# A change to a kernel

A Trainium2 kernel in raw Bass. Each change is traced through the code before it is run; then its result is given, and at the end why.

## The inputs

The reference program's inputs, by name, type and shape:

~~~text
x: float32 [16, 128, 512]
ctx_2048: float32 [16, 128, 512]
L0_xattn_w: float32 [512]
L0_xattn_u: float32 [512]
L0_ffn_gate_w: float32 [8, 512]
L0_ffn_expert_gate_w: float32 [8, 256, 512]
L0_ffn_expert_up_w: float32 [8, 256, 512]
L0_ffn_expert_down_w: float32 [8, 512, 256]
L0_ffn_shared_gate_w: float32 [1024, 512]
L0_ffn_shared_up_w: float32 [1024, 512]
L0_ffn_shared_down_w: float32 [512, 1024]
L0_ffn_shared_expert_gate_w: float32 [1, 512]
~~~

## The kernel

This version passes the check below. Parts that the changes do not touch are left out, as marked.

~~~python
from contextlib import ExitStack
import concourse.bass as bass
from concourse import mybir
F32, F16, I32, U32 = mybir.dt.float32, mybir.dt.float16, mybir.dt.int32, mybir.dt.uint32
ALU, ACT, AX = mybir.AluOpType, mybir.ActivationFunctionType, mybir.AxisListType
ds = bass.ds
P = 128
B, T, H = 16, 128, 512
E, IE, IS, TOPK = 8, 256, 1024, 2
HC = H // P
IC = IE // P
SU = IS // IE
# ... lines 13 to 19 stand in the diff
XS = 1024.0
EPS = 1e-5
# ... lines 22 to 25 left out
WKV0 = E * UW
SH0 = WKV0 + 4 * 2 * H
# ... lines 28 to 36 stand in the diff
def span(ap, start, n):
    return ap[:, start:start + n] if isinstance(start, int) else ap[:, ds(start, n)]
def rows(dram, t):
    return dram[t * P:(t + 1) * P, :] if isinstance(t, int) else dram[ds(t * P, P), :]
# ... lines 41 to 48 stand in the diff
        turn(i, j=i - LAG, se=i - LAG, he=i - (LAG + 1), le=i - (LAG + 2))
    turn(LAG + E - 1, j=E - 1, he=E - 2, le=E - 3)
    turn(LAG + E, j=E, le=E - 2)
    with eng.Fori(LAG + E + 1, B - 2) as i:
        turn(i, j=i - LAG)
# ... lines 54 to 62 left out
def build(nc, x, ctx_t, wu, wr, wgu, wd, out):
    ctx = ExitStack()
    with ctx:
        def sb(name, shape, dt=F32):
            return ctx.enter_context(nc.sbuf_tensor(name, shape, dt))
        def bank(name):
# ... lines 69 to 80 stand in the diff
        hb = [sb(f"hb{i}", [P, IE]) for i in range(2)]
        hx = [sb(f"hx{i}", [P, 2 * IE], F16) for i in range(2)]
        junk = sb("junk", [P, GUW // 2], mybir.dt.bfloat16)
        ident, ones, tri = sb("ident", [P, P]), sb("ones", [P, P]), sb("tri", [P, P])
# ... lines 85 to 88 left out
        ssq, ssqe = sb("ssq", [P, 2 * SU]), sb("ssqe", [P, 4])
        scw, scf, sci = sb("scw", [P, 2]), sb("scf", [P, 10]), sb("sci", [P, 9], I32)
# ... lines 91 to 117 stand in the diff
        HT, DN = bank("HT"), bank("DN")
        small_ld, x_ld, c_ld, e_ld = sems("small_ld x_ld c_ld e_ld")
        sh_ld, sh_lo = sems("sh_ld0 sh_ld1 sh_ld2 sh_ld3"), sems("sh_lo0 sh_lo1 sh_lo2 sh_lo3")
        xn_st, out_st, added = sems("xn_st out_st added")
        consts, tables, tables_act = sems("consts tables tables_act")
        stat1, agg1, norm1, k_rdy, k_t, kp1, exps, v1, v2 = sems(
            "stat1 agg1 norm1 k_rdy k_t kp1 exps v1 v2")
        scans, nd, rcp, ymul, y_rdy, y_t, x1_rdy, stat2, agg2, norm2 = sems(
            "scans nd rcp ymul y_rdy y_t x1_rdy stat2 agg2 norm2")
        xn_rdy, xn_t, x_hi, x_lo, logits, lg_rdy, gate_tanh, top, gated = sems(
            "xn_rdy xn_t x_hi x_lo logits lg_rdy gate_tanh top gated")
# ... lines 129 to 136 stand in the diff
        def wkv(t, r, n=1):
            if isinstance(t, int):
                return wall[:, WKV0 + ((t % 2) * 4 + r) * H:WKV0 + ((t % 2) * 4 + r + n) * H]
            return wall[:, ds((t % 2) * (4 * H) + (WKV0 + r * H), n * H)]
        def wkv_chunk(t, r, c):
            off = WKV0 + r * H + c * T
            if isinstance(t, int):
                return wall[:, (t % 2) * 4 * H + off:(t % 2) * 4 * H + off + T]
            return wall[:, ds((t % 2) * (4 * H) + off, T)]
# ... lines 146 to 152 stand in the diff
            return wall16[:, 2 * base + off:2 * base + off + n] if isinstance(base, int) \
                else wall16[:, ds(base * 2 + off, n)]
        def gate_up(base, lo, c, n=1):
            return split(base, lo * GUW + c * 2 * IE, n * 2 * IE)
        def down(base, lo, c, n=1):
# ... lines 158 to 162 left out
        def plain(eng):
            eng.sem_inc(waited, 1)
        block = ctx.enter_context(nc.Block())
        @block.sync
        def _(sp):
            def load_x(t):
                wait_from(sp, out_st, (t - (NB - 1)) * 16)
                plain(sp)
                wait_from(sp, x_ld, t * 16)
                plain(sp)
                sp.dma_start(xrow(t), rows(x, t)).then_inc(x_ld, 16)
            def load_ctx(t):
                wait_from(sp, y_rdy, t - 1)
                plain(sp)
                wait_from(sp, c_ld, t * 16)
                plain(sp)
                sp.dma_start(part(cb, t), rows(ctx_t, t)).then_inc(c_ld, 16)
# ... lines 180 to 186 stand in the diff
                wait_from(sp, out_st, j * 16)
                plain(sp)
                sp.dma_start(rows(out, j), xrow(j)).then_inc(out_st, 16)
            def load_expert(e):
                base = (e + 1) * UW
                wait_from(sp, e_ld, e * 32)
                plain(sp)
                if not (isinstance(e, int) and e < 2):
                    for s in range(SU):
                        sp.wait_ge(sh_lo[s], 1)
                src = (wgu[e], wd[e]) if isinstance(e, int) else tuple(
                    w[ds(e, 1), :, :].rearrange("a p n -> (a p) n") for w in (wgu, wd))
                sp.dma_start(span(wall, base, GUW), src[0]).then_inc(e_ld, 16)
                sp.dma_start(span(wall, base + GUW, DW), src[1]).then_inc(e_ld, 16)
            sp.dma_start(wu_sb[:], wu).then_inc(small_ld, 16)
# ... lines 202 to 211 stand in the diff
                sp.dma_start(span(wall, (4 + s) * UW + GUW, DW), wd[E + s]).then_inc(sh_ld[s], 16)
# ... lines 213 to 221 stand in the diff
                if se is not None and not (isinstance(se, int) and se < 2):
                    load_expert(se)
                if not is_first:
# ... lines 225 to 241 stand in the diff
        @block.gpsimd
# ... lines 243 to 251 stand in the diff
            link(pool.memset(ones[:], 1.0))
            link(pool.memset(ident[:], 0.0))
            link(pool.affine_select(out=ident[:], in_=ident[:], compare_op=ALU.not_equal, fill=1.0,
                                    base=0, pattern=[[-1, P]], channel_multiplier=1))
            link(pool.affine_select(out=tri[:], in_=ones[:], compare_op=ALU.is_gt, fill=0.0,
# ... lines 257 to 268 stand in the diff
                pool.wait_ge(stats_rdy, t + 1)
                wait_from(pool, used, t)
                plain(pool)
                nc.gpsimd.tensor_scalar(nrm[:, k, 0:1], mv[:, k, 1:2], EPS, None, ALU.add).then_inc(steps, 1)
                nc.gpsimd.tensor_scalar(nrm[:, k, 1:2], mv[:, k, 0:1], -1.0, None, ALU.mult).then_inc(steps, 1)
# ... lines 274 to 276 left out
                nc.gpsimd.tensor_tensor(nrm[:, k, 3:4], nrm[:, k, 1:2], nrm[:, k, 2:3], ALU.mult).then_inc(steps, 1)
            def second_product(t):
                pool.wait_ge(c_ld, t * 16 + 16)
                pool.wait_ge(exps, t + 1)
                nc.gpsimd.tensor_tensor(wkv(t, 3), wkv(t, 2), part(cb, t), ALU.mult).then_inc(v2, 1)
            def expert_lo(e, k):
# ... lines 283 to 289 left out
                ins = nc.gpsimd.tensor_tensor(lo, span(wall, raw, GUW // 2), hi, ALU.subtract)
                if k == 2:
                    ins.then_inc(w_lo, 1)
            def scales(k, row):
                base = 0 if isinstance(k, int) and k == 0 else k * SCALE_STEPS + 1
                TS, n = nc.gpsimd.tensor_scalar, 0
                def step(ins, wait=True):
                    nonlocal n
                    n += 1
                    ins.then_inc(scale_step, 1)
                    if wait:
                        pool.wait_ge(scale_step, base + n)
                        plain(pool)
# ... lines 303 to 314 left out
                step(TS(sci[:, 4:9], scf[:, 4:9], float(1 << 23), None, ALU.mult))
# ... lines 316 to 325 stand in the diff
                    norm(i + 1, 0, agg1, norm1, k_rdy)
                second_product(i)
                if le is not None:
                    for k in range(3):
# ... lines 330 to 348 stand in the diff
                    pool.wait_ge(gather[r], (j - r) // GATHERS * 16)
# ... lines 350 to 356 stand in the diff
                pool.indirect_dma_start(xg[r], None, xn_dram, bass.IndirectOffsetOnAxis(ap=idx[r][:, 0:1], axis=0)
                                        ).then_inc(gather[r], 16)
            def add_rows(j, r):
                wait_from(pool, added, j * 16)
                plain(pool)
                pool.tensor_copy(adx[r][:], span(idsi, j, 1)).then_inc(adx_rdy, 1)
# ... lines 363 to 366 left out
                pool.indirect_dma_start(out, bass.IndirectOffsetOnAxis(ap=adx[r][:, 0:1], axis=0), ye[r], None,
                                        compute_op=ALU.add).then_inc(added, 16)
# ... lines 369 to 384 left out
        def _(act):
# ... lines 386 to 390 left out
            nc.scalar.activation(wkvc[:, 6, :], wkvc[:, 5, :], ACT.Exp).then_inc(tables_act, 1)
# ... lines 392 to 399 left out
            def second_norm(t):
                act.wait_ge(norm2, (t + 1) * NORM_STEPS)
# ... lines 402 to 408 stand in the diff
            def both_exps(t):
# ... lines 410 to 414 left out
                nc.scalar.activation(wkv(t, 0), wkv(t, 1), ACT.Exp).then_inc(exps, 1)
            def act_hi(t):
                act.wait_ge(xn_t, t + 1)
                if not isinstance(t, int) or t >= NX:
                    act.wait_ge(gu, (t - NX + 1) * SU)
# ... lines 420 to 459 left out
            def expert_piece(e, k):
# ... lines 461 to 470 left out
                else:
                    act.wait_ge(w_hi, e * 3 + (2 * SU + 2 + k - 3))
                    plain(act)
                    nc.scalar.activation(raw, raw, ACT.Copy, scale=scale(e, S_GU if k < 5 else S_D)).then_inc(w_ws, 1)
            first_norm(0)
# ... lines 476 to 482 stand in the diff
                    if se is not None:
# ... lines 484 to 520 left out
                piece(4)
# ... lines 522 to 529 stand in the diff
                n = SU * j
                unit_hi(n - 1, 1)
                for u in range(SU):
                    unit_tanh(n + u, u % 2, SHARED)
                    beside(u)
                    if u < SU - 1:
                        unit_hi(n + u, u % 2)
            def last_of_mix(u):
# ... lines 538 to 545 left out
                        expert_square(E - 1, k)
# ... lines 547 to 555 stand in the diff
            def gathered_hi(j, r):
                act.wait_ge(g_t, j + 1)
                wait_from(act, gu, N_EXP + j - 1)
                nc.scalar.activation(xe[r][:, 0:H], XT[:], ACT.Copy, scale=XS).then_inc(g_hi, 1)
            def expert_unit(j, r, ahead=True):
                e = act.value_load(span(eidi[0:1, :], j, 1), min_val=0, max_val=E - 1)
                if ahead:
                    gathered_hi(j + 1, 1 - r)
                unit_hi(N_EXP + j - 1, (N_EXP + 1 + r) % 2)
                unit_tanh(N_EXP + j, (N_EXP + r) % 2, e)
            act.wait_ge(rt_pos, 2)
# ... lines 567 to 575 left out
        def _(pe):
# ... lines 577 to 592 left out
            def router(t, sums_before=None):
                pe.wait_ge(x_lo, t + 1)
                if isinstance(t, int) and t == 0:
                    pe.wait_ge(wr_lo, 1)
                wait_from(pe, lg_rdy, t)
                if sums_before is not None:
                    pe.wait_ge(sq_red, sums_before)
                for m in range(3 * HC):
                    c, (xp, wp) = m // 3, HI_LO[m % 3]
                    ins = nc.tensor.matmul(LG[:, 0:RN], span(xt, (t % NX) * (2 * H) + (xp * H + c * P), P),
                                           wr_hl[:, wp, c * RN:(c + 1) * RN], start=m == 0, stop=m == 3 * HC - 1)
                ins.then_inc(logits, 1)
            def sum_squares(k, squares, routed):
                pe.wait_ge(sq, squares)
                wait_from(pe, lg_rdy, routed)
                wait_from(pe, sq_red, k)
                if isinstance(k, int) and k == 1:
                    nc.tensor.matmul(LG[:, 0:2 * SU], ones[:], ssq[:], start=True, stop=True).then_inc(sq_sum, 1)
# ... lines 611 to 616 stand in the diff
                    ins = nc.tensor.matmul(GU[par][:], lhs(xp, c), gate_up(base, wp, c), start=m == 0,
# ... lines 618 to 632 left out
            def unit(n, par, lhs, base, before, between=None):
# ... lines 634 to 642 left out
                products(par, lhs, base, 6, 3 * HC).then_inc(gu, 1)
            def shared_down(j, u):
                return sh_base(u), u == 0, u == SU - 1, j
            def shared_units(j, beside=lambda u: None):
                lhs = lambda xp, c: span(xt, (j % NX) * (2 * H) + (xp * H + c * P), P)
                for u in range(SU):
                    if isinstance(j, int) and j == 0:
                        pe.wait_ge(sh_lo[u], 1)
                    if u >= 2:
                        before = shared_down(j, u - 2)
                    else:
                        before = None if isinstance(j, int) and j == 0 else shared_down(j - 1, SU - 2 + u)
                    unit(SU * j + u, u % 2, lhs, sh_base(u), before)
                    beside(u)
# ... lines 657 to 669 stand in the diff
                        sum_squares(1, 2 * SU + 1, 0)
# ... lines 671 to 679 stand in the diff
                    if not is_last:
                        keys_t(i + 1)
                    y_back(i)
# ... lines 683 to 708 stand in the diff
                wait_from(pe, g_lo, j)
# ... lines 710 to 712 left out
            def expert_unit(j, r, ahead=True):
                base = expert_of(j)
                if isinstance(j, int) and j < 2:
                    before = shared_down(B - 1, SU - 2 + j)
                else:
                    before = (expert_of(j - 2), True, True, j + (B - 2))
                pe.wait_ge(g_lo, j + 1)
                unit(N_EXP + j, r % 2, lambda xp, c: xe[r % 2][:, xp * H + c * P:xp * H + (c + 1) * P], base, before,
                     (lambda: gathered_t(j + 1, (r + 1) % GATHERS)) if ahead else None)
# ... lines 722 to 736 left out
        def _(dve):
            TT, STT = nc.vector.tensor_tensor, nc.vector.scalar_tensor_tensor
# ... lines 739 to 752 left out
            def add_now(t):
# ... lines 754 to 756 left out
                TT(now, now, before, ALU.add).then_inc(nd, 1)
# ... lines 758 to 763 left out
            def quotient(t):
# ... lines 765 to 771 stand in the diff
                                        ALU.mult).then_inc(y_rdy, 1)
# ... lines 773 to 787 left out
            def act_lo(t):
                dve.wait_ge(x_hi, t + 1)
                STT(xt_row(t, 1), XT[:], XS, xt_row(t, 0), ALU.mult, ALU.subtract).then_inc(x_lo, 1)
            def top2_gate(t):
                dve.wait_ge(lg_rdy, t + 1)
                plain(dve)
                nc.vector.max(mx8[:], lgt[:, 0:E]).then_inc(top, 1)
                dve.wait_ge(top, t * TOP_STEPS + 1)
                plain(dve)
                nc.vector.max_index(ix8[:], mx8[:], lgt[:, 0:E]).then_inc(top, 1)
# ... lines 798 to 808 stand in the diff
                    plain(dve)
# ... lines 810 to 816 left out
                ins.then_inc(sq_red, 1)
                dve.wait_ge(sq_red, k + 1)
                TS = nc.vector.tensor_scalar
                TS(sci[:, 0:2], scw[:].bitcast(I32), 23, None, ALU.logical_shift_right).then_inc(exponents, 1)
# ... lines 821 to 824 left out
            def shared_lo(s):
                raw, base = (4 + s) * UW, sh_base(s)
                dve.wait_ge(w_hi, 2 * s + 3)
                STT(gate_up(base, 1, 0, HC), span(wall, raw, GUW), scale(SHARED, S_GU), gate_up(base, 0, 0, HC),
                    ALU.mult, ALU.subtract)
                STT(down(base, 1, 0, IC), span(wall, raw + GUW, DW), scale(SHARED, S_D), down(base, 0, 0, IC),
                    ALU.mult, ALU.subtract).then_inc(sh_lo[s], 1)
            def last_expert_lo():
                e = E - 1
                dve.wait_ge(w_hi, 2 * SU + 1 + 3 * E)
                STT(gate_up(e * UW, 1, 0, HC), span(wall, (e + 1) * UW, GUW), scale(e, S_GU),
                    gate_up(e * UW, 0, 0, HC), ALU.mult, ALU.subtract)
                STT(down(e * UW, 1, 0, IC), span(wall, (e + 1) * UW + GUW, DW), scale(e, S_D),
                    down(e * UW, 0, 0, IC), ALU.mult, ALU.subtract).then_inc(w_lo, 1)
# ... lines 839 to 858 left out
            link = Link(dve, tables)
# ... lines 860 to 875 left out
            read_sums(0)
# ... lines 877 to 883 stand in the diff
                keys(i)
                if not is_first:
# ... lines 886 to 892 stand in the diff
                scan_e(i)
# ... lines 894 to 917 left out
                if not (isinstance(i, int) and i < 2):
# ... lines 919 to 927 stand in the diff
                hidden_lo(n - 1, 1)
                for u in range(SU):
                    hidden(n + u, u % 2, SHARED)
                    if u == 1:
                        accumulate(j - 1)
                    beside(u)
                    if u < SU - 1:
                        hidden_lo(n + u, u % 2)
# ... lines 936 to 1003 stand in the diff
                STT(xe[r][:, H:2 * H], XT[:], XS, xe[r][:, 0:H], ALU.mult, ALU.subtract).then_inc(g_lo, 1)
            def expert_rows(j, r):
                e = dve.value_load(span(eidi[0:1, :], j, 1), min_val=0, max_val=E - 1)
                if isinstance(j, int) and j < 2:
# ... lines 1008 to 1021 stand in the diff
                    expert_rows(j - 2, r)
# ... lines 1023 to 1034 stand in the diff
def kernel(**inputs):
    import numpy as np
# ... lines 1037 to 1063 left out
~~~

## The check

Each version is built for the chip and then run in the instruction-level simulator with its race detector on. The run must end, and the outputs must be finite and agree with the reference within bounds. A version can fail by a data race, a semaphore race, a deadlock, NaN or inf, wrong values, a read of memory that it has not written, or a refusal by the build. The simulator fills memory that was never written with NaN and refuses most reads of bytes that still belong to an earlier tile.

## Change 1, to the kernel above

~~~diff
--- before.py
+++ after.py
@@ -13,7 +13,7 @@
 NSLOT = (TOPK * B * T + E * (P - 1)) // P
 GUW, DW = HC * 2 * IE, IC * H
 UW = GUW + DW
-LAG = 3
+LAG = 2
 NX = LAG + 1
 NB = 6
 SPLIT0 = 1
@@ -28,9 +28,11 @@
 N_EXP = SU * B
 GATHERS = 4
 PADS = B * T
+LISTS = E * B
+XW = H + E
 TOP_STEPS, GATE_STEPS, NORM_STEPS, SCALE_STEPS = 5, 1, 4, 10
 CONSTS, WKVC = 17, 6
-RT_EXP, RT_MASK = 2, 5
+LIST_STEPS, ZEROS, PROBS = 5, 5, 4
 def wait_from(eng, sem, value):
     if not (isinstance(value, int) and value <= 0):
         eng.wait_ge(sem, value)
@@ -41,8 +43,7 @@
 def turns(eng, turn):
     for i in range(SPLIT0):
         turn(i)
-    turn(SPLIT0, shared_split=0)
-    turn(SPLIT0 + 1, shared_split=2)
+    turn(SPLIT0, shared_split=True)
     turn(LAG, j=0, se=0)
     turn(LAG + 1, j=1, se=1, he=0)
     with eng.Fori(LAG + 2, LAG + E - 1) as i:
@@ -69,12 +70,13 @@
             return ctx.enter_context(nc.psum_tensor(name, [P, 512], F32))
         def sems(names):
             return [ctx.enter_context(nc.semaphore(n)) for n in names.split()]
-        xn_dram = nc.dram_tensor("xn_rows", (B * T + P, H), F32).ap()
-        ids_dram = nc.dram_tensor("slots", (NSLOT * P, 2), I32).ap()
+        xn_dram = nc.dram_tensor("xn_rows", (B * T + P, XW), F32).ap()
+        ids_dram = nc.dram_tensor("lists", ((LISTS + 1) * P, 1), I32).ap()
+        ids_tiles = ids_dram.rearrange("(r p) a -> r (p a)", p=P)
         wall = sb("wall", [P, SH0 + SU * UW])
         wall16 = wall[:, :].bitcast(F16)
         xt = sb("xt", [P, NX * 2 * H], F16)
-        xb, cb = sb("xb", [P, NB * H]), sb("cb", [P, 2 * H])
+        xb, cb = sb("xb", [P, NB * XW]), sb("cb", [P, 2 * H])
         kb, yb, xnb = sb("kb", [P, H]), sb("yb", [P, H]), sb("xnb", [P, H])
         growth, decay = sb("growth", [P, HC * T]), sb("decay", [P, HC * T])
         th = [sb(f"th{i}", [P, IE]) for i in range(2)]
@@ -91,27 +93,27 @@
         scl = sb("scl", [P, (E + 2) * 5])
         lgt, mx8, ix8 = sb("lgt", [P, RN]), sb("mx8", [P, 8]), sb("ix8", [P, 8], U32)
         sg = sb("sg", [P, 1])
-        lga, mxa, ixa = sb("lga", [P, B * E]), sb("mxa", [P, B * TOPK]), sb("ixa", [P, B * TOPK])
+        lga, mxa, chosen = sb("lga", [P, B * E]), sb("mxa", [P, B]), sb("chosen", [P, TOPK])
         gate = sb("gate", [P, B])
-        posi, pairs = sb("posi", [P, TOPK, B], I32), sb("pairs", [P, TOPK, B, 2], I32)
+        ones2, mask, pos2 = sb("ones2", [P, TOPK, E]), sb("mask", [P, E]), sb("pos2", [P, TOPK, E])
+        starts, counts, pos = sb("starts", [P, E]), sb("counts", [P, E]), sb("pos", [P, E])
+        posf = sb("posf", [P, TOPK])
+        posi, toki, listi = sb("posi", [P, TOPK], I32), sb("toki", [P, 1], I32), sb("listi", [P, 1], I32)
         eidi, idsi, wsl = sb("eidi", [P, NSLOT], I32), sb("idsi", [P, NSLOT], I32), sb("wsl", [P, NSLOT])
         idx = [sb(f"idx{i}", [P, 1], I32) for i in range(GATHERS)]
         adx = [sb(f"adx{i}", [P, 1], I32) for i in range(2)]
-        iota8, iotaj, restart = sb("iota8", [P, E]), sb("iotaj", [P, NSLOT]), sb("restart", [P, E * B])
+        iota8, iotaj, iotap = sb("iota8", [P, E]), sb("iotaj", [P, NSLOT]), sb("iotap", [P, 1])
         gy = sb("gy", [P, 2])
         def taken(n, at=[0]):
             at[0] += n
             return cb[:, at[0] - n:at[0]]
-        r_d, r_m, r_one0, r_one1, r_mask = taken(B * E), taken(B * TOPK), taken(B * E), taken(B * E), taken(B * E)
-        r_tot, r_incl, r_pos, r_prod = growth[:, 0:128], growth[:, 128:256], growth[:, 256:384], growth[:, 384:512]
-        r_sum, r_inv, r_posf = taken(B), taken(B), taken(TOPK * B)
+        r_d, r_sum, r_inv = taken(B * E), taken(B), taken(B)
         r_cnt, r_tiles, r_end, r_off = taken(E).bitcast(I32), taken(E), taken(E), taken(E)
-        r_cmp, r_eid = taken(NSLOT * E), taken(NSLOT)
-        ids_back = yb[0:NSLOT, 0:2 * P].bitcast(I32).rearrange("j (p a) -> j p a", a=2)
-        ids_float, ids_weight = yb[0:NSLOT, 2 * P:3 * P], yb[0:NSLOT, 3 * P:4 * P]
+        r_cmp, r_eid, r_row, r_one, r_of = taken(NSLOT * E), taken(NSLOT), taken(E), taken(E), taken(2)
+        ids_back, ids_float = yb[0:NSLOT, 0:P].bitcast(I32), yb[0:NSLOT, P:2 * P]
         late = [(B - NB + k) % NB for k in range(NB)]
-        xg = [xb[:, k * H:(k + 1) * H] for k in late[0:GATHERS]]
-        ye = [xb[:, k * H:(k + 1) * H] for k in late[GATHERS:]]
+        xg = [xb[:, k * XW:(k + 1) * XW] for k in late[0:GATHERS]]
+        ye = [xb[:, k * XW:k * XW + H] for k in late[GATHERS:]]
         xe = [kb[:, :].bitcast(F16), xnb[:, :].bitcast(F16)]
         KT, YT, XT, LG = bank("KT"), bank("YT"), bank("XT"), bank("LG")
         GU = [bank("GU0"), bank("GU1")]
@@ -129,8 +131,8 @@
         gu, tanh, a1, h_rdy, h_t, h_hi, h_lo, dn, dn_free = sems("gu tanh a1 h_rdy h_t h_hi h_lo dn dn_free")
         sq, sq_sum, sq_red, exponents, scale_step, w_hi, w_ws, w_lo = sems(
             "sq sq_sum sq_red exponents scale_step w_hi w_ws w_lo")
-        rt, rt_exp, rt_sums, rt_pos, ids_zero, ids_zst, scattered, ids_ld, ids_f, ids_t, ids_rdy = sems(
-            "rt rt_exp rt_sums rt_pos ids_zero ids_zst scattered ids_ld ids_f ids_t ids_rdy")
+        token, masked, ranked, listed, probs_st, weighed, rt, rt_exp, rt_pos, ids_zero, ids_zst, scattered, ids_ld, ids_f, ids_t, ids_rdy = sems(
+            "token masked ranked listed probs_st weighed rt rt_exp rt_pos ids_zero ids_zst scattered ids_ld ids_f ids_t ids_rdy")
         gather = sems("gather0 gather1 gather2 gather3")
         idx_rdy, adx_rdy, g_t, g_hi, g_lo, wr_lo, gyr, waited = sems(
             "idx_rdy adx_rdy g_t g_hi g_lo wr_lo gyr waited")
@@ -146,7 +148,7 @@
         def part(buf, t):
             return buf[:, (t % 2) * H:(t % 2 + 1) * H] if isinstance(t, int) else buf[:, ds((t % 2) * H, H)]
         def xrow(t):
-            return span(xb, (t % NB) * H, H)
+            return span(xb, (t % NB) * XW, H)
         def xt_row(t, lo):
             return span(xt, (t % NX) * (2 * H) + lo * H, H)
         def split(base, off, n):
@@ -180,7 +182,7 @@
             def store_xn(t):
                 sp.wait_ge(xn_rdy, t + 1)
                 plain(sp)
-                sp.dma_start(rows(xn_dram, t), xnb[:]).then_inc(xn_st, 16)
+                sp.dma_start(rows(xn_dram, t)[:, 0:H], xnb[:]).then_inc(xn_st, 16)
             def store_sum(j):
                 sp.wait_ge(dn_free, j + 1)
                 plain(sp)
@@ -202,10 +204,11 @@
             sp.dma_start(wr_raw[:], wr).then_inc(small_ld, 16)
             load_x(0)
             load_ctx(0)
-            sp.wait_ge(ids_zero, 3)
-            sp.dma_start(ids_dram.rearrange("(j p) a -> j (p a)", p=P),
-                         xnb[0:NSLOT, 0:2 * P].bitcast(I32)).then_inc(ids_zst, 16)
-            sp.dma_start(xn_dram[PADS:PADS + P, :], yb[:]).then_inc(ids_zst, 16)
+            sp.wait_ge(ids_zero, 2)
+            sp.dma_start(ids_tiles[0:LISTS, :], xnb[:, 0:P].bitcast(I32)).then_inc(ids_zst, 16)
+            sp.dma_start(ids_tiles[LISTS:LISTS + 1, :], xnb[0:1, 0:P].bitcast(I32)).then_inc(ids_zst, 16)
+            sp.dma_start(xn_dram[PADS:PADS + P, 0:H], yb[:]).then_inc(ids_zst, 16)
+            sp.dma_start(xn_dram[PADS:PADS + P, H:XW], yb[:, 0:E]).then_inc(ids_zst, 16)
             sp.dma_start(out[PADS:PADS + P, :], yb[:]).then_inc(ids_zst, 16)
             for s in range(SU):
                 sp.dma_start(span(wall, (4 + s) * UW, GUW), wgu[E + s]).then_inc(sh_ld[s], 16)
@@ -213,9 +216,10 @@
                 if s == 0:
                     load_x(1)
                     load_ctx(1)
+                    load_x(2)
             load_expert(0)
             load_expert(1)
-            def turn(i, j=None, se=None, he=None, le=None, shared_split=None):
+            def turn(i, j=None, se=None, he=None, le=None, shared_split=False):
                 is_first, is_last = isinstance(i, int) and i == 0, isinstance(i, int) and i == B - 1
                 if not is_first and not is_last:
                     load_ctx(i + 1)
@@ -225,17 +229,18 @@
                     store_xn(i - 1)
                 if j is not None and not (isinstance(j, int) and j == 0):
                     store_sum(j - 1)
-                if not (isinstance(i, int) and i >= B - 2):
+                if not (isinstance(i, int) and (i == 0 or i >= B - 2)):
                     load_x(i + 2)
             turns(sp, turn)
             store_xn(B - 1)
             sp.wait_ge(y_rdy, B)
             load_expert(E - 1)
-            for j in range(B - LAG - 1, B - 1):
+            store_sum(B - LAG - 1)
+            sp.wait_ge(rt, PROBS)
+            sp.dma_start(xn_dram[0:PADS, H:XW].rearrange("(t p) e -> p t e", p=P),
+                         r_d.rearrange("p (t e) -> p t e", e=E)).then_inc(probs_st, 16)
+            for j in range(B - LAG, B - 1):
                 store_sum(j)
-            sp.wait_ge(scattered, TOPK * B * 16)
-            sp.dma_start(ids_back.rearrange("j p a -> j (p a)"),
-                         ids_dram.rearrange("(j p) a -> j (p a)", p=P)).then_inc(ids_ld, 16)
             store_sum(B - 1)
             sp.wait_ge(out_st, 16 * B)
             sp.wait_ge(added, 16 * NSLOT)
@@ -243,9 +248,7 @@
         def _(pool):
             link = Link(pool, consts)
             pool.memset(yb[:], 0.0).then_inc(ids_zero, 1)
-            slots = xnb[0:NSLOT, 0:2 * P].bitcast(I32).rearrange("j (p a) -> j p a", a=2)
-            pool.memset(slots[:, :, 1:2], 0).then_inc(ids_zero, 1)
-            pool.iota(slots[:, :, 0:1], [[1, P]], base=PADS, channel_multiplier=0).then_inc(ids_zero, 1)
+            pool.iota(xnb[:, 0:P].bitcast(I32), [[1, P]], base=PADS, channel_multiplier=0).then_inc(ids_zero, 1)
             for buf in (ssq, ssqe, scf, sci):
                 link(pool.memset(buf[:], 0))
             link(pool.memset(mhalf[:], -0.5))
@@ -257,12 +260,11 @@
                                     base=0, pattern=[[1, P]], channel_multiplier=-1))
             link(pool.iota(decay[:], [[0, HC], [1, T]], base=0, channel_multiplier=0,
                            allow_small_or_imprecise_dtypes=True))
-            for k in range(TOPK):
-                link(pool.iota(pairs[:, k, :, 0:1], [[P, B]], base=0, channel_multiplier=1))
-            for buf, pattern in (iota8, [[1, E]]), (iotaj, [[1, NSLOT]]), (restart, [[0, E], [1, B]]):
-                link(pool.iota(buf[:], pattern, base=0, channel_multiplier=0,
+            link(pool.iota(toki[:], [[0, 1]], base=0, channel_multiplier=1))
+            for buf, pattern, channel in ((iota8, [[1, E]], 0), (iotaj, [[1, NSLOT]], 0), (iotap, [[0, 1]], 1),
+                                          (starts, [[B * T, E]], 0), (counts, [[B * T, E]], 0)):
+                link(pool.iota(buf[:], pattern, base=0, channel_multiplier=channel,
                                allow_small_or_imprecise_dtypes=True))
-            link(pool.tensor_scalar(restart[:], restart[:], 1.0, None, ALU.min))
             link(pool.memset(warm[:], 0.0))
             assert link.n == CONSTS
             def norm(t, k, stats_rdy, steps, used):
@@ -316,10 +318,24 @@
                 step(pool.tensor_copy(span(scl, row * 5, 5).bitcast(I32), sci[:, 4:9]))
                 assert n == SCALE_STEPS
             norm(0, 0, agg1, norm1, k_rdy)
+            def scatter(t):
+                if isinstance(t, int) and t == 0:
+                    pool.wait_ge(ids_zst, ZEROS * 16)
+                else:
+                    pool.wait_ge(scattered, t * (TOPK * 16))
+                    plain(pool)
+                    pool.tensor_scalar(toki[:], toki[:], P, None, ALU.add).then_inc(token, 1)
+                    pool.wait_ge(token, t)
+                    plain(pool)
+                pool.wait_ge(listed, t * LIST_STEPS + LIST_STEPS)
+                plain(pool)
+                for k in range(TOPK):
+                    pool.indirect_dma_start(ids_dram, bass.IndirectOffsetOnAxis(ap=posi[:, k:k + 1], axis=0),
+                                            toki[:], None).then_inc(scattered, 16)
             scales(0, ROUTER)
             nc.gpsimd.tensor_scalar(scale(ROUTER, YINV), scale(ROUTER, TANH), 2.0, None,
                                     ALU.mult).then_inc(scale_step, 1)
-            def turn(i, j=None, se=None, he=None, le=None, shared_split=None):
+            def turn(i, j=None, se=None, he=None, le=None, shared_split=False):
                 if not (isinstance(i, int) and i == 0):
                     norm(i - 1, 1, agg2, norm2, xn_rdy)
                 if not (isinstance(i, int) and i == B - 1):
@@ -330,19 +346,22 @@
                         expert_lo(le, k)
                 if se is not None:
                     scales(se + 2, se)
-                if shared_split == 0:
+                if not (isinstance(i, int) and i < 3):
+                    scatter(i - 3)
+                if shared_split:
                     scales(1, SHARED)
             turns(pool, turn)
             norm(B - 1, 1, agg2, norm2, xn_rdy)
             scales(E + 1, E - 1)
-            pool.wait_ge(ids_zst, 48)
-            pool.wait_ge(rt_pos, 1)
-            for t in range(B):
-                for k in range(TOPK):
-                    pool.indirect_dma_start(ids_dram, bass.IndirectOffsetOnAxis(ap=posi[:, k, t:t + 1], axis=0),
-                                            pairs[:, k, t, :], None).then_inc(scattered, 16)
-            pool.wait_ge(ids_rdy, 2)
+            for t in range(B - 3, B):
+                scatter(t)
+            pool.wait_ge(scattered, TOPK * B * 16)
+            pool.wait_ge(rt_pos, 2)
+            pool.indirect_dma_start(ids_back, None, ids_tiles,
+                                    bass.IndirectOffsetOnAxis(ap=listi[0:NSLOT, 0:1], axis=0)).then_inc(ids_ld, 16)
+            pool.wait_ge(ids_rdy, 1)
             pool.wait_ge(xn_st, 16 * B)
+            pool.wait_ge(probs_st, 16)
             pool.wait_ge(out_st, 16 * (B - 2))
             def gather_tile(j, r):
                 if not isinstance(j, int):
@@ -350,7 +369,7 @@
                 elif j >= GATHERS:
                     pool.wait_ge(gather[r], j // GATHERS * 16)
                 pool.tensor_copy(idx[r][:], span(idsi, j, 1)).then_inc(idx_rdy, 1)
-                wait_from(pool, g_t, j - GATHERS + 1)
+                wait_from(pool, weighed, j - GATHERS + 1)
                 plain(pool)
                 pool.wait_ge(idx_rdy, j + 1)
                 plain(pool)
@@ -402,7 +421,7 @@
                 wait_from(act, xn_t, t)
                 wait_from(act, xn_st, 16 * t)
                 if isinstance(t, int) and t == 0:
-                    act.wait_ge(ids_zst, 48)
+                    act.wait_ge(ids_zst, ZEROS * 16)
                 plain(act)
                 nc.scalar.activation(xnb[:], xrow(t), ACT.Identity, bias=nrm[:, 1, 3:4],
                                      scale=nrm[:, 1, 2:3]).then_inc(xn_rdy, 1)
@@ -476,7 +495,7 @@
             act.wait_ge(scale_step, SCALE_STEPS + 1)
             nc.scalar.activation(wr_hl[:, 0, :], wr_raw[:], ACT.Copy, scale=scale(ROUTER, S_GU)).then_inc(w_hi, 1)
             shared_square(0)
-            def turn(i, j=None, se=None, he=None, le=None, shared_split=None):
+            def turn(i, j=None, se=None, he=None, le=None, shared_split=False):
                 is_first, is_last = isinstance(i, int) and i == 0, isinstance(i, int) and i == B - 1
                 n = None if j is None else j * SU
                 def square_(k):
@@ -522,8 +541,8 @@
                 piece(5)
                 if is_first:
                     shared_square(3)
-                if shared_split is not None:
-                    for s in (shared_split, shared_split + 1):
+                if shared_split:
+                    for s in range(SU):
                         shared_hi(s)
             turns(act, turn)
             def shared_tile(j, beside=lambda u: None):
@@ -547,9 +566,8 @@
                 if u == 3:
                     expert_piece(E - 1, 0)
             shared_tile(B - LAG, last_of_mix)
-            act.wait_ge(rt, RT_EXP)
+            act.wait_ge(rt, 1)
             nc.scalar.activation(r_d, r_d, ACT.Exp).then_inc(rt_exp, 1)
-            nc.scalar.activation(r_m, r_m, ACT.Exp).then_inc(rt_exp, 1)
             shared_tile(B - LAG + 1, lambda u: expert_piece(E - 1, 1 + u) if u < 2 else None)
             for j in range(B - LAG + 2, B):
                 shared_tile(j)
@@ -611,6 +629,13 @@
                     return
                 nc.tensor.matmul(LG[:, 0:2], ones[:], ssqe[:, 0:2], start=True, stop=False)
                 nc.tensor.matmul(LG[:, 0:2], ones[:], ssqe[:, 2:4], start=False, stop=True).then_inc(sq_sum, 1)
+            def ranks(t):
+                pe.wait_ge(masked, t * 2 + 2)
+                pe.wait_ge(lg_rdy, t + 2 if not isinstance(t, int) else min(t + 2, B))
+                if isinstance(t, int) and t == B - 1:
+                    pe.wait_ge(sq_red, E + 2)
+                nc.tensor.matmul(LG[:, 16:16 + E], tri[:], mask[:], start=True, stop=True)
+                nc.tensor.matmul(LG[:, 16 + E:16 + 2 * E], ones[:], mask[:], start=True, stop=True).then_inc(ranked, 1)
             def products(par, lhs, base, first, last):
                 for m in range(first, last):
                     c, (xp, wp) = m // 3, HI_LO[m % 3]
@@ -657,13 +682,11 @@
             pe.wait_ge(consts, CONSTS)
             sum_squares(0, 1, 0)
             keys_t(0)
-            def turn(i, j=None, se=None, he=None, le=None, shared_split=None):
+            def turn(i, j=None, se=None, he=None, le=None, shared_split=False):
                 is_first, is_last = isinstance(i, int) and i == 0, isinstance(i, int) and i == B - 1
                 if j is None:
                     if not is_first:
                         xn_t_(i - 1)
-                    if i >= 2:
-                        router(i - 2, 2)
                     keys_t(i + 1)
                     y_back(i)
                     if is_first:
@@ -671,9 +694,13 @@
                 else:
                     def beside(u):
                         if u == 0:
-                            router(i - 2, E + 1 if se is None else i - 1)
+                            if not (isinstance(i, int) and i < 4):
+                                pe.wait_ge(listed, (i - 4) * LIST_STEPS + 2)
+                            router(i - 2, E + 1 if se is None else i + (2 - LAG))
                         if u == 1:
                             xn_t_(i - 1)
+                        if u == 2 and not (isinstance(i, int) and i < 3):
+                            ranks(i - 3)
                         if u == 2 and se is not None:
                             sum_squares(se + 2, se * 3 + (2 * SU + 4), i - 1)
                     shared_units(j, beside)
@@ -683,26 +710,20 @@
             turns(pe, turn)
             def last_of_mix(u):
                 if u == 0:
+                    pe.wait_ge(listed, (B - 4) * LIST_STEPS + 2)
                     router(B - 2, E + 1)
                 if u == 1:
                     xn_t_(B - 1)
+                    ranks(B - 3)
                 if u == 2:
+                    pe.wait_ge(listed, (B - 3) * LIST_STEPS + 2)
                     router(B - 1)
+                    ranks(B - 2)
                     sum_squares(1 + E, 2 * SU + 1 + 3 * E, B)
             shared_units(B - LAG, last_of_mix)
-            def route_sums(u):
-                if u > 0:
-                    return
-                pe.wait_ge(rt, RT_MASK)
-                pe.wait_ge(sq_red, E + 2)
-                nc.tensor.matmul(KT[:, 0:B * E], tri[:], r_mask, start=True, stop=True)
-                nc.tensor.matmul(LG[:, 0:B * E], ones[:], r_mask, start=True, stop=True).then_inc(rt_sums, 1)
-            shared_units(B - LAG + 1, route_sums)
-            for j in range(B - LAG + 2, B):
-                shared_units(j)
-            pe.wait_ge(ids_f, 2)
-            nc.tensor.transpose(KT[:, 0:NSLOT], ids_float, ident[0:NSLOT, 0:NSLOT])
-            nc.tensor.transpose(KT[:, NSLOT:2 * NSLOT], ids_weight, ident[0:NSLOT, 0:NSLOT]).then_inc(ids_t, 1)
+            shared_units(B - LAG + 1, lambda u: ranks(B - 1) if u == 0 else None)
+            pe.wait_ge(ids_f, 1)
+            nc.tensor.transpose(KT[:, 0:NSLOT], ids_float, ident[0:NSLOT, 0:NSLOT]).then_inc(ids_t, 1)
             def gathered_t(j, r):
                 pe.wait_ge(gather[r], 16 * (j // GATHERS + 1) if isinstance(j, int)
                            else ((j - r) // GATHERS) * 16 + 16)
@@ -765,7 +786,7 @@
                 dve.wait_ge(rcp, t * HC + HC)
                 wait_from(dve, y_t, t)
                 if isinstance(t, int) and t == 0:
-                    dve.wait_ge(ids_zst, 48)
+                    dve.wait_ge(ids_zst, ZEROS * 16)
                 TT(yb[:], wkv(t, 3), wkv(t, 2), ALU.mult).then_inc(ymul, 1)
                 dve.wait_ge(ymul, t + 1)
                 nc.vector.tensor_scalar(grid(yb[:])[:, :, 0:1], grid(part(cb, t))[:, :, 0:1], 1.0, None,
@@ -798,11 +819,28 @@
                 dve.wait_ge(gate_tanh, t + 1)
                 nc.vector.tensor_scalar(span(gate, t, 1), sg[:], 0.5, 0.5, ALU.mult, ALU.add).then_inc(gated, 1)
                 nc.vector.tensor_scalar(span(lga, t * E, E), lgt[:, 0:E], 1.0, None, ALU.mult).then_inc(top, 1)
-                nc.vector.tensor_scalar(span(mxa, t * TOPK, TOPK), mx8[:, 0:TOPK], 1.0, None,
-                                        ALU.mult).then_inc(top, 1)
+                nc.vector.tensor_scalar(span(mxa, t, 1), mx8[:, 0:1], 1.0, None, ALU.mult).then_inc(top, 1)
                 dve.wait_ge(top, t * TOP_STEPS + 2)
-                nc.vector.tensor_scalar(span(ixa, t * TOPK, TOPK), ix8[:, 0:TOPK], 1.0, None,
-                                        ALU.mult).then_inc(top, 1)
+                wait_from(dve, masked, t * 2)
+                nc.vector.tensor_scalar(chosen[:], ix8[:, 0:TOPK], 1.0, None, ALU.mult).then_inc(top, 1)
+            def choices(t):
+                dve.wait_ge(top, t * TOP_STEPS + TOP_STEPS)
+                wait_from(dve, listed, t * LIST_STEPS)
+                TT(ones2[:], iota8[:].unsqueeze(1).to_broadcast([P, TOPK, E]),
+                   chosen[:].unsqueeze(2).to_broadcast([P, TOPK, E]), ALU.is_equal).then_inc(masked, 1)
+                dve.wait_ge(masked, t * 2 + 1)
+                TT(mask[:], ones2[:, 0, :], ones2[:, 1, :], ALU.add).then_inc(masked, 1)
+            def places(t):
+                dve.wait_ge(ranked, t + 1)
+                TT(pos[:], counts[:], LG[:, 16:16 + E], ALU.add).then_inc(listed, 1)
+                dve.wait_ge(listed, t * LIST_STEPS + 1)
+                TT(counts[:], counts[:], LG[:, 16 + E:16 + 2 * E], ALU.add).then_inc(listed, 1)
+                TT(pos2[:], ones2[:], pos[:].unsqueeze(1).to_broadcast([P, TOPK, E]), ALU.mult).then_inc(listed, 1)
+                dve.wait_ge(listed, t * LIST_STEPS + 3)
+                nc.vector.tensor_reduce(posf[:], pos2[:], AX.X, ALU.add).then_inc(listed, 1)
+                dve.wait_ge(listed, t * LIST_STEPS + 4)
+                wait_from(dve, scattered, t * (TOPK * 16))
+                nc.vector.tensor_scalar(posi[:], posf[:], 1.0, None, ALU.mult).then_inc(listed, 1)
             def read_sums(k):
                 if not isinstance(k, int) or k > 0:
                     dve.wait_ge(scale_step, k * SCALE_STEPS + 1)
@@ -877,7 +915,7 @@
             dve.wait_ge(w_hi, 1)
             STT(wr_hl[:, 1, :], wr_raw[:], scale(ROUTER, S_GU), wr_hl[:, 0, :], ALU.mult,
                 ALU.subtract).then_inc(wr_lo, 1)
-            def turn(i, j=None, se=None, he=None, le=None, shared_split=None):
+            def turn(i, j=None, se=None, he=None, le=None, shared_split=False):
                 is_first, is_last = isinstance(i, int) and i == 0, isinstance(i, int) and i == B - 1
                 n = None if j is None else j * SU
                 later = n is not None and not (isinstance(j, int) and j == 0)
@@ -886,7 +924,9 @@
                     residual(i - 1)
                 if not is_last:
                     stats1(i + 1)
-                if shared_split == 0:
+                if not (isinstance(i, int) and i < 3):
+                    choices(i - 3)
+                if shared_split:
                     read_sums(1)
                 if later:
                     hidden_lo(n - 1, 1)
@@ -919,9 +959,11 @@
                     top2_gate(i - 2)
                 if se is not None:
                     read_sums(se + 2)
-                if shared_split is not None:
-                    shared_lo(shared_split)
-                    shared_lo(shared_split + 1)
+                if not (isinstance(i, int) and i < 3):
+                    places(i - 3)
+                if shared_split:
+                    for s in range(SU):
+                        shared_lo(s)
             turns(dve, turn)
             def shared_tile(j, beside=lambda u: None):
                 n = SU * j
@@ -936,68 +978,63 @@
             def last_of_mix(u):
                 if u == 0:
                     residual(B - 1)
+                    choices(B - 3)
                 if u == 1:
                     top2_gate(B - 2)
                     act_lo(B - 1)
                 if u == 2:
+                    places(B - 3)
+                    choices(B - 2)
+                if u == 3:
+                    read_sums(E + 1)
                     top2_gate(B - 1)
-                    read_sums(E + 1)
-            shared_tile(B - LAG, last_of_mix)
+                    places(B - 2)
+                    choices(B - 1)
+                    probabilities()
             step = Link(dve, rt)
-            def te(ap):
-                return ap.rearrange("p (t e) -> p t e", t=B)
-            def et(ap):
-                return ap.rearrange("p (e t) -> p e t", e=E)
-            def choice(k, buf):
-                return buf[:, :].rearrange("p (t k) -> p t k", k=TOPK)[:, :, k:k + 1]
-            def route_choices():
+            def probabilities():
+                r3 = r_d.rearrange("p (t e) -> p t e", e=E)
                 dve.wait_ge(top, TOP_STEPS * B)
-                step(TT(te(r_d), te(lga[:]), choice(0, mxa).to_broadcast([P, B, E]), ALU.subtract))
-                step(TT(r_m.rearrange("p (t k) -> p t k", k=TOPK), mxa[:, :].rearrange("p (t k) -> p t k", k=TOPK),
-                        choice(0, mxa).to_broadcast([P, B, TOPK]), ALU.subtract))
-                assert step.n == RT_EXP
-                for k, one in enumerate((r_one0, r_one1)):
-                    step(TT(te(one), iota8[:].unsqueeze(1).to_broadcast([P, B, E]),
-                            choice(k, ixa).to_broadcast([P, B, E]), ALU.is_equal))
-                step(TT(r_mask, r_one0, r_one1, ALU.add))
-                assert step.n == RT_MASK
-                dve.wait_ge(rt_exp, 2)
-                step(nc.vector.tensor_reduce(r_sum, te(r_d), AX.X, ALU.add))
+                step(TT(r3, lga[:, :].rearrange("p (t e) -> p t e", e=E),
+                        mxa[:].unsqueeze(2).to_broadcast([P, B, E]), ALU.subtract))
+                dve.wait_ge(rt_exp, 1)
+                step(nc.vector.tensor_reduce(r_sum, r3, AX.X, ALU.add))
                 step(nc.vector.reciprocal(r_inv, r_sum))
-                for k in range(TOPK):
-                    step(TT(pairs[:, k, :, 1:2].bitcast(F32), choice(k, r_m), r_inv.unsqueeze(2), ALU.mult))
-            def route_slots():
-                dve.wait_ge(rt_sums, 1)
-                step(nc.vector.tensor_copy(et(r_tot), LG[:, 0:B * E].rearrange("p (t e) -> p e t", t=B)))
-                step(nc.vector.tensor_tensor_scan(r_incl, restart[:], r_tot, 0.0, ALU.mult, ALU.add))
-                step(TT(r_tot, r_incl, r_tot, ALU.subtract))
-                count = et(r_incl)[:, :, B - 1:B]
-                step(nc.vector.tensor_scalar(r_cnt.unsqueeze(2), count, float(P - 1), None, ALU.add))
-                step(nc.vector.tensor_scalar(r_cnt, r_cnt, P.bit_length() - 1, None, ALU.logical_shift_right))
+                step(TT(r3, r3, r_inv.unsqueeze(2).to_broadcast([P, B, E]), ALU.mult))
+                assert step.n == PROBS
+            def tiles_of_lists():
+                TS = nc.vector.tensor_scalar
+                dve.wait_ge(listed, LIST_STEPS * B)
+                step(TT(r_one, counts[:], starts[:], ALU.subtract))
+                step(TS(r_cnt, r_one, float(P - 1), None, ALU.add))
+                step(TS(r_cnt, r_cnt, P.bit_length() - 1, None, ALU.logical_shift_right))
                 step(nc.vector.tensor_copy(r_tiles, r_cnt))
                 step(nc.vector.tensor_tensor_scan(r_end, ones[:, 0:E], r_tiles, 0.0, ALU.mult, ALU.add))
                 step(TT(r_off, r_end, r_tiles, ALU.subtract))
-                step(STT(et(r_tot), r_off.unsqueeze(2).to_broadcast([P, E, B]), float(P), et(r_tot),
-                         ALU.mult, ALU.add))
-                step(TT(te(r_pos), KT[:, 0:B * E].rearrange("p (t e) -> p t e", t=B),
-                        r_tot.rearrange("p (e t) -> p t e", e=E), ALU.add))
-                for k, one in enumerate((r_one0, r_one1)):
-                    step(TT(r_prod, r_pos, one, ALU.mult))
-                    step(nc.vector.tensor_reduce(r_posf[:, k * B:(k + 1) * B], te(r_prod), AX.X, ALU.add))
-                nc.vector.tensor_copy(posi[:, :, :].rearrange("p k t -> p (k t)"), r_posf).then_inc(rt_pos, 1)
+                step(TS(r_one, r_end, iotap[:], None, ALU.is_le))
+                step(nc.vector.tensor_reduce(r_of[:, 0:1], r_one, AX.X, ALU.add))
+                step(TS(r_of[:, 0:1], r_of[:, 0:1], float(E - 1), None, ALU.min))
+                step(TS(r_one, iota8[:], r_of[:, 0:1], None, ALU.is_equal))
+                step(STT(r_row, iota8[:], float(B), r_off, ALU.mult, ALU.subtract))
+                step(TT(r_row, r_row, r_one, ALU.mult))
+                step(nc.vector.tensor_reduce(r_of[:, 1:2], r_row, AX.X, ALU.add))
+                step(TS(listi[:], r_of[:, 1:2], iotap[:], float(LISTS), ALU.add, ALU.min))
                 step(TT(r_cmp.rearrange("p (j e) -> p j e", e=E), iotaj[:].unsqueeze(2).to_broadcast([P, NSLOT, E]),
                         r_end.unsqueeze(1).to_broadcast([P, NSLOT, E]), ALU.is_ge))
                 step(nc.vector.tensor_reduce(r_eid, r_cmp.rearrange("p (j e) -> p j e", e=E), AX.X, ALU.add))
-                nc.vector.tensor_scalar(eidi[:], r_eid, float(E - 1), None, ALU.min).then_inc(rt_pos, 1)
-            route_choices()
-            shared_tile(B - LAG + 1, lambda u: route_slots() if u == 0 else None)
-            for j in range(B - LAG + 2, B):
-                shared_tile(j, lambda u: last_expert_lo() if (j, u) == (B - 1, 0) else None)
+                TS(eidi[:], r_eid, float(E - 1), None, ALU.min).then_inc(rt_pos, 2)
+            shared_tile(B - LAG, last_of_mix)
+            def route_ends(u):
+                if u == 0:
+                    places(B - 1)
+                if u == 1:
+                    tiles_of_lists()
+                if u == 2:
+                    last_expert_lo()
+            shared_tile(B - LAG + 1, route_ends)
             dve.wait_ge(ids_ld, 16)
-            nc.vector.tensor_copy(ids_float.unsqueeze(2), ids_back[:, :, 0:1]).then_inc(ids_f, 1)
-            nc.vector.tensor_copy(ids_weight.unsqueeze(2), ids_back[:, :, 1:2].bitcast(F32)).then_inc(ids_f, 1)
+            nc.vector.tensor_copy(ids_float, ids_back).then_inc(ids_f, 1)
             dve.wait_ge(ids_t, 1)
-            nc.vector.tensor_copy(wsl[:], KT[:, NSLOT:2 * NSLOT]).then_inc(ids_rdy, 1)
             nc.vector.tensor_copy(idsi[:], KT[:, 0:NSLOT]).then_inc(ids_rdy, 1)
             def gathered_lo(j, r):
                 dve.wait_ge(g_hi, j + 1)
@@ -1008,14 +1045,17 @@
                     dve.wait_ge(out_st, 16 * B)
                 else:
                     dve.wait_ge(added, j * 16 - 16)
+                dve.wait_ge(weighed, j + 1)
                 dve.wait_ge(dn, j + (N_EXP + 1))
                 nc.vector.tensor_scalar(ye[r], DN[:], scale(e, YINV), span(wsl, j, 1), ALU.mult,
                                         ALU.mult).then_inc(dn_free, 1)
-            def expert_unit(j, r, ahead=True):
+            def expert_unit(j, q, ahead=True):
+                r = q % 2
                 e = dve.value_load(span(eidi[0:1, :], j, 1), min_val=0, max_val=E - 1)
                 if ahead:
                     gathered_lo(j + 1, 1 - r)
                 hidden_lo(N_EXP + j - 1, 1 - r)
+                nc.vector.tensor_scalar(span(wsl, j, 1), span(xg[q], e + H, 1), 1.0, None, ALU.mult).then_inc(weighed, 1)
                 if isinstance(j, int) and j == 1:
                     accumulate(B - 1)
                 if not (isinstance(j, int) and j < 2):
@@ -1023,12 +1063,13 @@
                 hidden(N_EXP + j, r, e)
             dve.wait_ge(rt_pos, 2)
             gathered_lo(0, 0)
-            for j in range(4):
-                expert_unit(j, j % 2)
-            with dve.Fori(2, NSLOT // 2) as m:
-                expert_unit(m * 2, 0)
-                expert_unit(m * 2 + 1, 1)
-            expert_unit(NSLOT - 1, 0, ahead=False)
+            for j in range(GATHERS):
+                expert_unit(j, j)
+            with dve.Fori(1, (NSLOT - GATHERS) // GATHERS + 1) as m:
+                for q in range(GATHERS):
+                    expert_unit(m * GATHERS + q, q)
+            for j in range(NSLOT // GATHERS * GATHERS, NSLOT):
+                expert_unit(j, j % GATHERS, ahead=j < NSLOT - 1)
             expert_rows(NSLOT - 2, NSLOT % 2)
             hidden_lo(N_EXP + NSLOT - 1, 0)
             expert_rows(NSLOT - 1, (NSLOT - 1) % 2)
~~~

### Trace

1. The diff in order.
- Constants: `LAG` 3→2, so `NX` = 3; `LISTS` = 128, `XW` = 520, `ZEROS` = 5, `PROBS` = 4, `LIST_STEPS` = 5.
- `turns`: one turn carries the whole shared split.
- Buffers: `xb` rows widen to 520; `ids_dram` becomes 129 lists of 128; new `ones2, mask, pos2, counts, starts, pos, posf, toki, listi, chosen, iotap`; `posi` shrinks to `[P, TOPK]`; `cb` and `yb` scratch is recut.
- Semaphores: `token masked ranked listed probs_st weighed` in, `rt_sums` out.
- SP: five fills, `load_x(2)` earlier, a probability store, ids read removed.
- Pool: new iotas, `scatter` per tile, an indirect list read, `gather_tile` waits `weighed`.
- ACT: waits renumbered, one Exp fewer.
- PE: `ranks` into LG columns 16:32, extra `listed` waits, one ids transpose.
- DVE: `choices`, `places`, `probabilities`, `tiles_of_lists`, weights read from `xg`, a loop of four.

2. Turn schedule. Turns 0 and 1 have j None; turn 2 is j=0, se=0; turn 3 is j=1, se=1, he=0; the loop is i=4..8 with se=2..6; turn 9 has j=7, turn 10 has j=8. Expert 7 comes at the end by `load_expert(E - 1)`. The dropped `if i >= 2: router(i - 2, 2)` had no turn left. `router` asks `sq_red` for i + 0: 2 at i=2, 3 at i=3, matching sums already issued in earlier turns. Sound.

3. Constants and scratch. Six Pool links went (two pairs iotas, three iotas, one min); six arrive (`toki` plus five), so 17 holds. The `cb` takings are 128+16+16+32+312+39+8+8+2 = 561 of 1024. `xb` grows 192 bytes while `xt` loses 2048, and the other new tiles are small.

4. Fills. `ids_zero` reaches 2 (yb memset, xnb iota). Five DMAs raise `ids_zst` to 80, and ACT, DVE and scatter(0) wait `ZEROS * 16`. The last list, index 128, is filled by the one-row DMA, and pad rows of `xn_dram` get both column ranges. Every DRAM byte gathered later has a writer.

5. LG bank: does PE write while DVE reads? `ranks(t)` follows `router(t+1)` and waits `lg_rdy` t+2, so the router result was consumed. `sum_squares(se + 2...)` is issued after `ranks(i - 3)` with no `listed` wait, which looks like a PSUM collision with `places`. DVE, however, runs `read_sums(se + 2)` before `places(i - 3)`, and the former consumes that sum's result; so the DVE read comes after the matmul. The next PE write is the router in turn i+1, behind `listed` (i-3)*5+2, which covers both LG reads in `places`. The first waiting turn is i=4, value 2. `start=True` clears bits for the bank, not data, by the Trainium skill's PSUM page, so columns 16:32 survive a sum.

6. Reuse of `chosen`, `mask`, `posi`. `top2_gate(i-2)` waits `masked` 2(i-2), set by choices(i-3) in the same turn. `choices(t)` waits `listed` 5t, so PE is done with the old mask and pos2 with the old `ones2`. `posi` waits `scattered` 32t, and Pool raises `toki` only after the same total. Both scatter DMAs share a semaphore, but only full totals are waited on.

7. Tail cycle check. PE tile 14: u0 waits `listed` 62 (places(12), turn 15); u1 ranks(13) wants masked 28 from DVE u0; u2 wants 67 from places(13) at DVE u2, which needs only unit n+2, already issued, and ranks(13). Then ranks(14) wants masked 30 from choices(14), same DVE step. DVE u3: `read_sums(E + 1)` comes first, letting Pool finish `scales(9, 7)` and reach scatter(13), which places(14) awaits through `scattered` 448. `probabilities` waits `rt_exp`, which ACT gives after its tile 14, whose expert piece depends on those scales. PE ranks(15) waits masked 32 and sq_red 10. `last_expert_lo` at tile 15 u2 needs ACT pieces 0–2, issued by u1. No cycle appears.

8. List arithmetic. `counts` starts at e*2048; tri gives strictly earlier rows, so slots are unique. For slot j, listi = 16e - off[e] + j, clamped to 128; unused slots read pads 2048..2175, whose probability columns are zero. `step.n` after probabilities is 4, as SP waits. `eidi` raises `rt_pos` by 2 in one increment; ACT, DVE and Pool wait for 2, and `listi` precedes it through linked steps. The overview states increments of 1 for compute, and the printed code does not show a builder limit, so a small doubt remains.

9. Gathered weights. `xg[q]` column 512+e, with e ≤ 7, lies within 520. `gathered_lo(j)` waited `g_hi`, behind PE's transpose and `gather[r]`, so tile j is present. Pool reuses a slot after `weighed` j-3, which also follows the transpose. Loop m=1..8 gives j 4..35, then 36..38; ahead is false only at 38. The probability store ends before the first gather by `probs_st`.

10. Does LAG=2 remove an ordering on `xt`? `shared_units` calls `unit(SU * j...)` before `beside(0)`, and `router(j)`, holding `pe.wait_ge(x_lo, t + 1)`, now sits in that beside. With LAG 3 the router of tile j ran a turn earlier. Now unit 4j reads tile j with no printed `x_lo` wait of its own. For j=0 `sh_lo[0]` comes from `shared_lo` at the end of DVE turn 1, the turn whose xn transpose is tile 0. For j from 1 to 14, PE ends turn j+1 with `y_back`, and the unit reuses GU[0] last read for unit 4j-2 in turn j+1. Either handshake carries `act_lo(j)` if DVE issues it earlier in that turn; the tail puts `act_lo(B - 1)` at u1, ahead of unit u2's hidden, which suggests it. The deciding order inside DVE's turn and `unit`'s waits are left out, so no failure follows from the printed lines.

11. Slot reuse with NX=3: `act_hi(t)` waits gu (t-2)*4, that is all units of tile t-3, after its router. t=3 waits 4. Closed.

12. Weighing: no certain fault was met. The riskiest access is unit 4j reading `xt` ahead of `router(j)`'s wait; the likely closing chain is DVE's in-turn order plus the GU handshake, partly unprinted. The LG reads close by `read_sums` before `places` and the `listed` waits. The forecast leans to a pass, with a data race on `xt` as the main alternative.

Verdict before the run: it passes the check (chance of passing: 64 in 100).

### Result

The version read memory that it had not written, or went out of bounds.

~~~text
RuntimeError: Attempt to read data for sbuf tensor xt (id: 7) accessed memory that's uninitialized
~~~

## Trying a fix

Step 10 found it: unit `SU * j` reads tile `j` before `router(j)` waits on `x_lo`. The uninitialized tensor `xt` (id: 7) is that operand; the message names no columns. `LAG = 2` removed the earlier router wait, so `shared_units` needs its own.

~~~diff
--- before.py
+++ after.py
@@ -670,4 +670,5 @@
                 return sh_base(u), u == 0, u == SU - 1, j
             def shared_units(j, beside=lambda u: None):
+                pe.wait_ge(x_lo, j + 1)
                 lhs = lambda xp, c: span(xt, (j % NX) * (2 * H) + (xp * H + c * P), P)
                 for u in range(SU):
~~~

The new wait precedes every matmul on tile `j`, and `act_lo(j)` itself waits for `x_hi`, so both halves are written. `router(j)` already waited for the same count just after the first unit. A deadlock would need `act_lo(j)` to depend on unit `4j`; the tail places `act_lo` one turn ahead, so that is unlikely. The main risk is a second fault further on, in the new list routing or the reused LG bank. Chance of passing: 69 in 100.

The patched version passed the check.

The run confirms that waiting for `x_lo` before the first unit of each tile cures the fault and that the added wait causes no deadlock in the simulator; the patched version was not run on a chip. No part of the change is given up. The forecast's "`router(j)` already waited for the same count just after the first unit" is false for tile 15: `router(B - 1)` is called in `last_of_mix`, before that tile's first unit. For the same reason "The new wait precedes every matmul on tile `j`" is false for tile 15: that router's matmuls come before the new wait, behind the router's own. The argument against a deadlock rests on the tail alone; where DVE issues `act_lo` in the earlier turns is left out, so only the run settles it.

## Why change 1 failed

The deciding rule is that engines are ordered only through semaphores, as the Trainium skill's overview states, and a wait covers only what its engine issues after it. With `LAG = 3`, `router(j)` ran one turn before unit 4j, and for tile 0 it came from the removed `if i >= 2: router(i - 2, 2)`. PE program order then carried its `x_lo` wait to the unit. On a chip the failing version could multiply stale bytes (not run).

The trace in hindsight. Step 10 found the place but did not settle it. It let the suspicion rest on "Either handshake carries `act_lo(j)` if DVE issues it earlier in that turn", an order it never established.

The printed code shows no such cover. For j=0 the only wait that `shared_units` prints before the unit is `sh_lo[u]`, which `shared_lo` raises for the weights, and which could cover `xt` only through an order on DVE that is not printed. The units' `GU` reuse guards a bank, and could cover `xt` only through an order on DVE that is not printed. The tail line `act_lo(B - 1)` belongs to tile 15, whose router runs during tile 14, so it says nothing of the first tiles.

Step 2 noted that the removed router line "had no turn left". It did not ask which wait left with it: tile 0's `pe.wait_ge(x_lo, t + 1)`, which had stood before the first unit; for tiles 1 to 14 the same wait left its place before unit 4j through `LAG = 2`.

Step 12 named this access as the riskiest but called the closing chain likely and still forecast a pass.

To carry over. When a pipeline lag is shortened, list each wait that protected a read only because another call ran a turn earlier, and check that it still precedes the first read of that tile, here `router(j)` against unit 4j.
